# A change to a kernel

A Trainium2 kernel in raw Bass. Each change is traced through the code before it is run; then its result is given, and at the end why.

## The inputs

From the reference program:

~~~python
kernel_name = 'mk_sandwich_d1_jaxref_r4_401f01'
_drawn_inputs = setup_inputs
def setup_inputs(seed: int=0):
    np.random.seed(seed)
    _w = jnp.asarray
    def _L0_attn_setup():
        import jax, jax.numpy as jnp
        import numpy as np
        EMBED_DIM = 256
        NUM_HEADS = 16
        HEAD_DIM = EMBED_DIM // NUM_HEADS
        BATCH = 2
        SEQ = 512
        key = jax.random.key(seed)
        ks = jax.random.split(key, 9)
        f16 = jnp.float16
        def w(k):
            return (jax.random.normal(k, (EMBED_DIM, EMBED_DIM), dtype=jnp.float32) * 0.02).astype(f16)
        def b(k):
            return (jax.random.normal(k, (EMBED_DIM,), dtype=jnp.float32) * 0.02).astype(f16)
        hidden = (jax.random.normal(ks[0], (BATCH, SEQ, EMBED_DIM), dtype=jnp.float32) * 0.5).astype(f16)
        return {'hidden_states': hidden, 'wq': w(ks[1]), 'bq': b(ks[2]), 'wk': w(ks[3]), 'bk': b(ks[4]), 'wv': w(ks[5]), 'bv': b(ks[6]), 'wo': w(ks[7]), 'bo': b(ks[8])}
    _L0_attn_in = _L0_attn_setup()
    def _L0_ffn_setup():
        import jax, jax.numpy as jnp
        import numpy as np
        D, F, E, K = (256, 688, 8, 2)
        key = jax.random.key(seed)
        k0, k1, k2, k3, k4 = jax.random.split(key, 5)
        s = 0.02
        x = jax.random.normal(k0, (2, 128, D), jnp.float32)
        Ws = jax.random.normal(k1, (D, E), jnp.float32) * s
        bs = jnp.zeros((E,), jnp.float32)
        Wg = jax.random.normal(k2, (E, D, F), jnp.float32) * s
        Wu = jax.random.normal(k3, (E, D, F), jnp.float32) * s
        Wd = jax.random.normal(k4, (E, F, D), jnp.float32) * s
        return {'x': x, 'Ws': Ws, 'bs': bs, 'Wg': Wg, 'Wu': Wu, 'Wd': Wd}
    _L0_ffn_in = _L0_ffn_setup()
    _d = {'L0_attn_hidden_states': _L0_attn_in['hidden_states'], 'L0_attn_wq': _L0_attn_in['wq'], 'L0_attn_bq': _L0_attn_in['bq'], 'L0_attn_wk': _L0_attn_in['wk'], 'L0_attn_bk': _L0_attn_in['bk'], 'L0_attn_wv': _L0_attn_in['wv'], 'L0_attn_bv': _L0_attn_in['bv'], 'L0_attn_wo': _L0_attn_in['wo'], 'L0_attn_bo': _L0_attn_in['bo'], 'L0_ffn_Ws': _L0_ffn_in['Ws'], 'L0_ffn_bs': _L0_ffn_in['bs'], 'L0_ffn_Wg': _L0_ffn_in['Wg'], 'L0_ffn_Wu': _L0_ffn_in['Wu'], 'L0_ffn_Wd': _L0_ffn_in['Wd']}
    _x0 = _d['L0_attn_hidden_states']
    _d['L0_attn_hidden_states'] = jax.random.normal(jax.random.fold_in(jax.random.key(seed), 1), (8, 512, 256), dtype=_x0.dtype)
    del _x0
    return _d
def setup_inputs(seed=0):
    import zlib
    import numpy as np
    out = dict(_drawn_inputs(seed))
    spreads = {'L0_ffn_bs': (0.0, 0.1)}
    factors = {}
    for name, (base, spread) in spreads.items():
        noise = np.random.default_rng([zlib.crc32(name.encode()), seed]).standard_normal(out[name].shape)
        drawn = base * np.exp(spread * noise) if base else spread * noise
        out[name] = jnp.asarray(drawn.astype(out[name].dtype))
    for name, factor in factors.items():
        out[name] = (out[name] * factor).astype(out[name].dtype)
    return out
~~~

## The kernel

This version passes the check below. Parts that the changes do not touch are left out, as marked.

~~~python
from contextlib import ExitStack
import concourse.bass as bass
from concourse import mybir
ALU = mybir.AluOpType
ACT = mybir.ActivationFunctionType
AX = mybir.AxisListType
F32 = mybir.dt.float32
F16 = mybir.dt.float16
BF16 = mybir.dt.bfloat16
U32 = mybir.dt.uint32
P = 128
B, T, D = 8, 512, 256
H, HD = 16, 16
KD = D // P
QT = T // P
G, J = 4, 4
NT = B * QT
E, F = 8, 688
FC = -(-F // P)
FR = F - (FC - 1) * P
TILES_OF = ((0,), (1, 3), (2,))
FILLS = [(j, tiles) for tiles in TILES_OF for j in range(J)]
S_MERGED = [((j,), qt) for qt in (2, 3) for j in range(J)] + [(heads, qt) for qt in (1, 0) for heads in ((0, 1), (2, 3))]
S_FILLS = [((j + J // 2) % J, tiles) for tiles in ((2, 0), (1,), (3,)) for j in range(J)]
CUTS = len(TILES_OF)
NF = len(FILLS)
def width(key_tiles):
    return sum(T - P * kt for kt in key_tiles)
P_COL = {(kt, j): sum(width(tiles) for _, tiles in FILLS[:i]) + width(tiles[:m])
         for i, (j, tiles) in enumerate(FILLS) for m, kt in enumerate(tiles)}
P_COLS = sum(width(tiles) for _, tiles in FILLS)
TOP = 2
TS = 2 * P
REGION = B * T + TS
TILES = (TOP * B * T + E * (TS - 1)) // TS
SPARE_TILES = TILES - TOP * B * T // TS
ROWS = E * REGION + (SPARE_TILES + 1) * TS
RESULTS = B * T + (E + SPARE_TILES + 1) * TS
W = D + 4
FIRST_TILE = 4 * G + 2
M_MAX = B * T // TS
WOVEN = G * B - FIRST_TILE
EARLY_TILES = WOVEN + 7
HOT = 16
LATER_TILES = TILES - EARLY_TILES
GAP = TILES - WOVEN
CP = FC // 2
GU_UP = (FC - 1) * P
GU_LAST = 2 * GU_UP
GU = GU_LAST + P // 2 + FR
UP_ROWS = GU - GU_LAST
PV_LAG = 7
LN_EPS = 1e-5
LN_EPS16 = 2.0 ** -24 * 168
WSCALE = 256.0
HSCALE = 64.0
MASK = -10000.0
INV_SCALE = float(HD) ** 0.5
def hold(eng, sem, value, spare):
    eng.wait_ge(sem, value)
    eng.sem_inc(spare, 1)
class Chain:
    def __init__(self, eng, sem, spare):
        self.eng, self.sem, self.spare, self.base, self.n = eng, sem, spare, 0, 0
    def link(self, ins):
        ins.then_inc(self.sem, 1)
        self.n += 1
        hold(self.eng, self.sem, self.base + self.n, self.spare)
    def mark(self, ins):
        ins.then_inc(self.sem, 1)
        self.n += 1
    def settle(self):
        hold(self.eng, self.sem, self.base + self.n, self.spare)
    def rebase(self, base):
        self.base, self.n = base, 0
def build(nc, x, wq, wk, wv, wo, bq, bk, bv, bo, ws, bs, wg, wu, wd, out):
    x1_dram = nc.dram_tensor("x1_rows", [NT * P, D], F16).ap()
    xs_dram = nc.dram_tensor("dispatch_rows", [ROWS, W // 2], F32).ap()
    ys_dram = nc.dram_tensor("expert_rows", [RESULTS, D], F32).ap()
    outer = ExitStack()
    with outer:
        def sb(stack, name, shape, dt):
            return stack.enter_context(nc.sbuf_tensor(name, shape, dt))
        def sem(name):
            return outer.enter_context(nc.semaphore(name))
        spare = sem("spare")
        bank = [outer.enter_context(nc.psum_tensor(f"bank{i}", [P, 512], F32)) for i in range(8)]
        keep = {
            "ident": sb(outer, "ident", [P, P], F16),
            "gu": [sb(outer, f"gu_part{i}", [P, E * KD * GU], F16) for i in range(2)],
            "wd": [sb(outer, f"wd_part{i}", [P, E * FC * D], F16) for i in range(2)],
            "slot": sb(outer, "slot", [P, QT, TOP], U32),
            "rows": sb(outer, "rows", [P, QT, TOP, W // 2], F32),
            "scattered": sem("scattered"),
            "cleared": sem("cleared"),
            "fill": sb(outer, "fill", [P, E], F32),
            "next": sb(outer, "next", [P, E + 1], F32),
            "ys_early": sem("ys_early"),
            "table": sb(outer, "later_table", [P, 2, LATER_TILES], U32),
            "table_ready": sem("table_ready"),
        }
        program(nc, sb, sem, spare, bank, keep, x, wq, wk, wv, wo, bq, bk, bv, bo, ws, bs, wg, wu, wd,
                x1_dram, xs_dram, ys_dram, out)
    return nc
def scatter_rows(gp, keep, xs_dram, part, parts):
    n = TOP * QT
    for i in range(part * n // parts, (part + 1) * n // parts):
        t, r = i // TOP, i % TOP
        gp.indirect_dma_start(
            out=xs_dram[:, :], in_=keep["rows"][:, t, r, :], in_offset=None,
            out_offset=bass.IndirectOffsetOnAxis(ap=keep["slot"][:, t, r:r + 1], axis=0),
        ).then_inc(keep["scattered"], 16)
def program(nc, sb, sem, spare, bank, keep, x, wq, wk, wv, wo, bq, bk, bv, bo, ws, bs, wg, wu, wd,
            x1_dram, xs_dram, ys_dram, out):
    x_v = x.rearrange("b (t p) d -> b p t d", p=P)
    x1_v = x1_dram.rearrange("(b t p) d -> b p t d", t=QT, p=P)
    ident = keep["ident"]
    stack = ExitStack()
    with stack:
        wq_sb = sb(stack, "wq_sb", [P, KD, G, P], F16)
        wk_sb = sb(stack, "wk_sb", [P, KD, G, P], F16)
        wv_sb = sb(stack, "wv_sb", [P, KD, D], F16)
        wo_sb = sb(stack, "wo_sb", [P, KD, D], F16)
        bq16 = sb(stack, "bq16", [P, G], F16)
        bk16 = sb(stack, "bk16", [P, G], F16)
        bq_sb = sb(stack, "bq_sb", [P, G], F32)
        bk_sb = sb(stack, "bk_sb", [P, G], F32)
        bv_sb = sb(stack, "bv_sb", [P, D], F16)
        bo_sb = sb(stack, "bo_sb", [P, D], F16)
        ws_f = sb(stack, "ws_f", [P, KD, E], F32)
        ws_r = sb(stack, "ws_r", [P, KD, E], F32)
        ws_part = sb(stack, "ws_part", [P, KD, 3, E], BF16)
        bs_sb = sb(stack, "bs_sb", [P, E], F32)
        mask = sb(stack, "mask", [P, T], F16)
        before = sb(stack, "before", [P, P], F16)
        ones = sb(stack, "ones", [P, P], F16)
        xin = sb(stack, "tile_in", [P, TS // P, W // 2], F32)
        clear = xin[:, :, :].rearrange("p t w -> p (t w)")[:, 0:D]
        tile_xT = [sb(stack, f"tile_xT{j}", [P, KD, TS], F16) for j in range(2)]
        y_sb = sb(stack, "tile_y", [P, TS // P, D], F32)
        dest = [sb(stack, f"tile_dest{j}", [P, TS // P], U32) for j in range(2)]
        share = [sb(stack, f"tile_share{j}", [P, TS // P], F32) for j in range(2)]
        table = sb(stack, "tile_table", [P, 2, EARLY_TILES], U32)
        one8 = sb(stack, "one8_early", [P, E], F32)
        iota_t = sb(stack, "iota_t", [P, G], F32)
        iota_s = sb(stack, "iota_s", [P, G], F32)
        stock = sb(stack, "stock", [P, E], F32)
        whole = sb(stack, "whole", [P, E, G], F32)
        new = sb(stack, "new_tiles", [P, E], F32)
        cum = sb(stack, "cum_early", [P, E], F32)
        start_row = sb(stack, "start_row", [P, E], F32)
        past = sb(stack, "past_early", [P, G, E], F32)
        own = sb(stack, "own_early", [P, G], F32)
        mine = sb(stack, "mine", [P, G, E], F32)
        mine_row = sb(stack, "mine_row", [P, G, E], F32)
        rowf = sb(stack, "rowf_early", [P, G], F32)
        used = sb(stack, "used", [P, E], F32)
        power = sb(stack, "power", [P, QT], F32)
        iota8 = sb(stack, "iota8", [P, E], F32)
        x_sb = sb(stack, "x_sb", [P, QT, D], F16)
        xr_sb = sb(stack, "xr_sb", [P, QT, D], F16)
        xn = sb(stack, "xn", [P, QT, D], F16)
        xnT = sb(stack, "xnT", [P, KD, T], F16)
        qT = sb(stack, "qT", [P, G, T], F16)
        kT = sb(stack, "kT", [P, G, T], F16)
        va = sb(stack, "va", [P, G, QT, J, HD + 1], F16)
        v16 = sb(stack, "v16", [P, QT, J * HD], F16)
        nmax = sb(stack, "nmax", [P, 2, QT, P], F16)
        pT = sb(stack, "pT", [P, P_COLS], F16)
        gap_y = qT[:, 0:2, :].rearrange("p g t -> p (g t)").bitcast(F32).rearrange("p (t d) -> p t d", d=D)
        pads = pT[:, 0:E * (TS // P) * W].bitcast(F32).rearrange("p (e t w) -> p e t w", t=TS // P, w=W // 2)
        scratch = xnT[:, :, :].rearrange("p k t -> p (k t)").bitcast(F32)
        over, later_past, later_mine = [scratch[:, at:at + n] for at, n in (
            (0, E * M_MAX), (E * M_MAX, LATER_TILES * (E + 1)), (E * M_MAX + LATER_TILES * (E + 1), LATER_TILES * (E + 1)))]
        over = over.rearrange("p (e m) -> p e m", e=E)
        later_past, later_mine = [a.rearrange("p (i e) -> p i e", e=E + 1) for a in (later_past, later_mine)]
        small = xn[:, :, :].rearrange("p t d -> p (t d)").bitcast(F32)
        iota_m, iota_i, iota9, one9 = small[:, 0:16], small[:, 16:16 + LATER_TILES], small[:, 48:57], small[:, 64:73]
        count, later_tiles, later_cum, later_start = small[:, 80:88], small[:, 96:105], small[:, 112:121], small[:, 128:137]
        later_own, later_row, later_ownc = [small[:, at:at + LATER_TILES] for at in (144, 176, 208)]
        pad_ids = small[:, 240:240 + E * (TS // P)].rearrange("p (e t) -> p e t", e=E)
        fill_u = small[:, 256:256 + E].bitcast(U32)
        unused = sb(stack, "unused", [P, 2, T], F16)
        rden = sb(stack, "rden", [P, QT, J], F32)
        att = sb(stack, "att", [P, QT, D], F16)
        attT = sb(stack, "attT", [P, KD, T], F16)
        y = sb(stack, "y", [P, QT, D], F16)
        x1 = y
        stats = sb(stack, "stats", [P, QT, 6], F32)
        mv = sb(stack, "mv", [P, QT, 2], F16)
        veps = sb(stack, "veps", [P, QT], F16)
        std = sb(stack, "std", [P, QT], F16)
        mean = sb(stack, "mean", [P, QT], F32)
        rstd = sb(stack, "rstd", [P, QT], F32)
        stage = [sb(stack, f"stage{j}", [P, FC * D], F32) for j in range(2)]
        hid = stage[0][:, :].rearrange("p (c n) -> p c n", c=CP)
        h1, h2 = [stage[1][:, :].bitcast(F16)[:, part * FC * D:(part + 1) * FC * D].rearrange("p (c n) -> p c n", c=CP)
                  for part in range(2)]
        logit = sb(stack, "logit", [P, QT, E], F32)
        top = sb(stack, "top", [P, QT, E], F32)
        topi = sb(stack, "topi", [P, QT, E], U32)
        topf = sb(stack, "topf", [P, QT, TOP], F32)
        pick = [sb(stack, f"pick{r}", [P, QT, E], F32) for r in range(TOP)]
        both = sb(stack, "both", [P, QT, E], F16)
        dif = sb(stack, "dif", [P, QT], F32)
        e1 = sb(stack, "e1", [P, QT], F32)
        den = sb(stack, "den", [P, QT], F32)
        wts = sb(stack, "wts", [P, QT, TOP], F32)
        row = sb(stack, "row", [P, QT, E], F32)
        prow = [sb(stack, f"prow{r}", [P, QT, E], F32) for r in range(TOP)]
        slotf = sb(stack, "slotf", [P, QT, TOP], F32)
        rows16 = keep["rows"][:, :, :, :].bitcast(F16)
        slot, xn2 = keep["slot"], rows16[:, :, 0, 0:D]
        ids = sb(stack, "ids", [P, QT, TOP], F32)
        spare_ids = sb(stack, "spare_ids", [P, SPARE_TILES + 1, TS // P], F32)
        last_gu = [part[:, (E - 1) * KD * GU:E * KD * GU].rearrange("p (k c) -> p k c", k=KD) for part in keep["gu"]]
        last_wd = [part[:, (E - 1) * FC * D:E * FC * D] for part in keep["wd"]]
        alone = [part[:, k, T * m:T * (m + 1)] for part in last_gu for k in range(KD) for m in range(2)]
        alone += [part[:, T * m:T * (m + 1)] for part in last_wd for m in range(FC * D // T)]
        alone += [part[:, :, :].rearrange("p k t -> p (k t)") for part in tile_xT]
        k_alone = [alone[J * g:J * (g + 1)] for g in range(G)]
        S_BANK, ST_BANK = (bank[0], bank[1]), (bank[2], bank[3])
        PV_BANK, Q_BANK, K_BANK, M_BANK = bank[4], bank[5], bank[6], bank[7]
        X_BANK, Y_BANK, C_BANK = K_BANK, M_BANK, Q_BANK
# ... lines 225 to 227 left out
        OUT = PV_BANK[:, :].rearrange("p (t j c) -> p t j c", t=QT, j=J)
        LOGITS_OF = [bank_[:, 0:QT * E].rearrange("p (t e) -> p t e", t=QT) for bank_ in (K_BANK, C_BANK)]
        RANKS_OF = [bank_[:, 64:64 + QT * E].rearrange("p (t e) -> p t e", t=QT) for bank_ in (K_BANK, C_BANK)]
        TOTAL_OF = [bank_[:, 128:128 + E] for bank_ in (K_BANK, C_BANK)]
        TT = TS // P
        N = NT // TT
        PAIR = 2
# ... lines 235 to 332 left out
        LAST = G * B - 1
        EARLY_AT = ({"q": (1, 2), "k": (3, 4), "v": (5,), "max": (6, 7), "attT": (7, 8), "xnT": (10, 11)},
# ... lines 335 to 337 left out
        TILE_AT = ({"q": (1,), "k": (3,), "v": (5,), "max": (7,), "attT": (9,), "xnT": (11,)},
# ... lines 339 to 341 left out
        AT_TILE_T = 6
        AT_UP = {2 * c: c for c in range(FC)}
        AT_DOWN, AT_LATE_DOWN = {7: 0, 9: 1, 11: 2}, {1: 3, 3: 4, 5: 5}
        def steps(grp, what):
            return (EARLY_AT if grp < FIRST_TILE else TILE_AT)[grp % G].get(what, ())
        def evicted_at(grp, what):
            if grp >= FIRST_TILE:
                at = grp * NF + steps(grp, what)[-1]
                return at + 1 if what == "v" else at
            return grp * NF + {"q": 3, "k": 5, "v": 7, "max": 8, "attT": 9, "xnT": 11, "y0": 1, "y1": 3, "xn2T": 11}[what]
# ... lines 352 to 360 left out
        NAMES = ("q", "k", "v", "max", "attT", "xnT", "y0", "y1", "xn2T", "logits", "ranks")
        EVICT_AT = {}
# ... lines 363 to 366 left out
        PLAN_OF = [0] + [1 + n // G for n in range(EARLY_TILES - 1)]
        PLANNED = {p: [n for n in range(EARLY_TILES) if PLAN_OF[n] == p] for p in range(PLAN_OF[-1] + 1)}
        FIRST_PLAN = 3
        NB = CP + 1
        def gap_block(m, n):
            gate_bank, up_bank = S_BANK[(CP * m + min(n, CP - 1)) % 2], ST_BANK[(CP * m + min(n, CP - 1)) % 2]
            if n < CP - 1:
                return slice(0, P), n, slice(0, 2 * TS), gate_bank[:, :], up_bank[:, :]
            if n == CP - 1:
                return slice(0, P), n, slice(0, TS), gate_bank[:, 0:TS], gate_bank[:, TS:2 * TS]
            both = up_bank[:, 0:TS]
            return slice(0, FR), CP - 1, slice(TS, 2 * TS), both[0:FR, :], both[P // 2:P // 2 + FR, :]
        def y_of(n):
            return y_sb if n < WOVEN or (n - WOVEN) % 2 else gap_y
        VALUES_AT = {8: (0, 1), 9: (2, 3), 10: (4, 5), 11: (6,)}
        LATE_AT = {0: (7,), 2: (8, 9), 3: (10, 11)}
        AT_TAKE_ATT, AT_TAKE_V = 4, 7
        AT_NEXT_NORM = ((0, 0), (0, 1), (0, 1), (0, 5), (0, 6))
        AT_FINISH = ((1, 4), (1, 5), (1, 6), (1, 7), (1, 10), (1, 11), (2, 1), (2, 2), (2, 3), (2, 4), (2, 7), (2, 8))
        AT_PLAN = ((0, 8), (0, 9), (0, 10), (0, 11))
        AT_ROUTE = ((3, 2), (3, 3), (3, 3), (3, 4), (3, 5), (3, 6))
        AT_SLOTS = ((3, 10), (3, 10), (3, 11), (3, 11))
        AT_SCATTER = ((0, None), (0, 1), (1, None), (2, None))
        HOME = {"q": 0, "max": 0, "k": 1, "y0": 1, "logits": 1, "ranks": 1, "v": 2, "attT": 2, "xnT": 2, "y1": 2,
                "xn2T": 2}
        TAIL_HOME = {"attT": 0, "y0": 1, "y1": 0, "xn2T": 0, "logits": 1, "ranks": 1}
        def uses_of():
            use, count = {}, [0, 0, 0]
            def add(what, of, home):
                use[what, of] = (home, count[home])
                count[home] += 1
# ... lines 398 to 411 left out
        USE, EARLY_USES = uses_of()
        MISC = (Q_BANK, K_BANK, M_BANK)
        FILLED, TAKEN = (q_filled, k_filled, m_filled), (q_taken, k_taken, m_taken)
        def wait_filled(eng, key):
            home, n = USE[key]
            eng.wait_ge(FILLED[home], n + 1)
        def wait_taken(eng, key):
            home, n = USE[key]
            eng.wait_ge(TAKEN[home], n + 1)
        def filled(key):
            return FILLED[USE[key][0]]
        def taken(key):
            return TAKEN[USE[key][0]]
        def misc(key):
            return MISC[USE[key][0]]
        PIECES = 3 * E
        EARLY = 4
        HELD = 3 * (E - 1)
        PIECES_OF = [2] * G + [1] * (2 * G + 1) + [0] * (G - 1) + [2, 1]
        LAST_PIECES = len(PIECES_OF) - 1
        PIECES_AT = {(grp // G, grp % G): tuple(range(EARLY + sum(PIECES_OF[:grp]), EARLY + sum(PIECES_OF[:grp + 1])))
                     for grp in range(G * B)}
        POOLED = tuple(range(EARLY)) + tuple(PIECES_AT[0, g][0] for g in range(G))
        LOW_RANK = [sum((m in POOLED) == (n in POOLED) for m in range(n)) for n in range(PIECES)]
        HIGH_AT = (6, 0, 5, 6)
        LOW_AT = ((8, 9), (2, 3), (7, 8), (8, 9))
        CLEARS = 2 * G
        def stage_of(n):
            which = n % 3
            if which == 1:
                return stage[n % 2][:, :]
            return stage[n % 2][:, 0:KD * F]
        def landed(n):
            return sum(16 * (4 if m % 3 == 1 else 1) for m in range(n % 2, n + 1, 2))
        def places(n, part):
            e, which = n // 3, n % 3
            if which == 1:
                return ((keep["wd"][part][:, e * (FC * D):(e + 1) * (FC * D)], stage_of(n)),)
            dst = keep["gu"][part][:, e * (KD * GU):(e + 1) * (KD * GU)].rearrange("p (k c) -> p k c", k=KD)
            src = stage_of(n).rearrange("p (k f) -> p k f", k=KD)
            at, last_at = (0, GU_LAST) if which == 0 else (GU_UP, GU_LAST + P // 2)
            return ((dst[:, :, at:at + GU_UP], src[:, :, 0:GU_UP]),
                    (dst[:, :, last_at:last_at + FR], src[:, :, GU_UP:F]))
        with nc.Block() as block:
            @block.sync
            def _(sp):
                def load_x(dst, b, signal):
                    sp.dma_start(dst[:, :, :], x_v[b, :, :, :]).then_inc(signal, 16)
# ... lines 460 to 464 left out
                        st = stage[n % 2]
                        sp.dma_start(st[:, 0:(FC - 1) * D].rearrange("p (c d) -> p c d", c=FC - 1),
                                     wd[e, 0:(FC - 1) * P, :].rearrange("(c p) d -> p c d", p=P)).then_inc(signal, 16)
                        for at, rows in ((0, FR), (FR, P // 2 - FR), (P // 2, FR)):
                            sp.dma_start(st[at:at + rows, (FC - 1) * D:FC * D],
                                         wd[e, (FC - 1) * P:(FC - 1) * P + rows, :]).then_inc(signal, 16)
                    else:
                        sp.dma_start(stage_of(n).rearrange("p (k f) -> p k f", k=KD),
                                     (wg, None, wu)[which][e, :, :].rearrange("(k p) f -> p k f", p=P)
                                     ).then_inc(signal, 16)
                def load_tile(n):
                    sp.wait_ge(plan_ready, PLAN_OF[n] + 1)
                    sp.wait_ge(keep["scattered"], 16 * TOP * QT * (PLAN_OF[n] + 2))
                    if n:
                        sp.wait_ge(tile_xT_mm, n)
                        sp.wait_ge(tile_taken, n)
                    else:
                        sp.wait_ge(keep["cleared"], 16 * CLEARS)
                    row = sp.value_load(table[0:1, 0, n:n + 1], min_val=0, max_val=ROWS - TS)
                    sp.dma_start(xin[:, :, :], xs_dram[bass.ds(row, TS), :].rearrange("(t p) d -> p t d", p=P)
                                 ).then_inc(tile_in, 16)
                def tile_behind(grp):
                    n = grp + 2 - FIRST_TILE
                    if 0 <= n < EARLY_TILES:
                        load_tile(n)
                def spread_k(of):
                    if of >= HOT + 2:
                        return
                    if of >= G:
                        sp.wait_ge(st_mm, NF * (of - G + 1))
                    wait_taken(sp, ("k", of))
                    for j in range(J):
                        sp.dma_start(k_alone[of % G][j][32 * j:32 * j + 32, :], kT[32 * j:32 * j + 32, of % G, :]
                                     ).then_inc(alone_in[of % G], 16)
                def batch(b):
                    def pieces(g):
                        for n in PIECES_AT[b, g]:
                            if n + 2 < PIECES:
                                load_piece(n + 2)
                    def clear_rows(g):
                        n = G * b + g - 2 * G
                        if 0 <= n < CLEARS:
                            rows = RESULTS // CLEARS
                            sp.wait_ge(const_ready, 1)
                            sp.dma_start(ys_dram[n * rows:(n + 1) * rows, :].rearrange("(n p) d -> p n d", p=P),
                                         clear.unsqueeze(1).broadcast_to([P, rows // P, D])
                                         ).then_inc(keep["cleared"], 16)
                    spread_k(G * b + 3)
                    pieces(0)
                    tile_behind(G * b)
                    if b < B - 2:
                        sp.wait_ge(xn_ready, b + 2)
                        load_x(x_sb, b + 2, x_in)
                    clear_rows(0)
                    spread_k(G * b + 4)
                    pieces(1)
                    tile_behind(G * b + 1)
                    if b:
                        sp.wait_ge(x1_ready, b)
                        sp.dma_start(x1_v[b - 1, :, :, :], x1[:, :, :]).then_inc(x1_out, 16)
                    load_x(xr_sb, b, xr_in)
                    clear_rows(1)
                    spread_k(G * b + 5)
                    pieces(2)
                    tile_behind(G * b + 2)
                    clear_rows(2)
                    spread_k(G * b + 6)
                    pieces(3)
                    tile_behind(G * b + 3)
                    clear_rows(3)
                sp.sem_inc(x1_out, 16)
                load_x(x_sb, 0, x_in)
                for dst, src in ((wq_sb[:, :, :, :], wq), (wk_sb[:, :, :, :], wk), (wv_sb[:, :, :], wv),
                                 (wo_sb[:, :, :], wo), (bq16[:, :], bq), (bk16[:, :], bk),
                                 (bv_sb[:, :], bv.partition_broadcast(P)),
                                 (bo_sb[:, :], bo.partition_broadcast(P)),
                                 (ws_f[:, :, :], ws.rearrange("(k p) e -> p k e", p=P)),
                                 (bs_sb[:, :], bs.partition_broadcast(P))):
                    sp.dma_start(dst, src).then_inc(w_in, 16)
                load_piece(0)
                sp.wait_ge(zero_ready, 1)
                load_piece(1)
                sp.wait_ge(xn_ready, 1)
                load_x(x_sb, 1, x_in)
                sp.wait_ge(spare_ready, 1)
                sp.dma_start(xs_dram[E * REGION:, :].rearrange("(e p t) w -> p e (t w)", p=P, t=TS // P),
                             spares.bitcast(F32).rearrange("p e t w -> p e (t w)")).then_inc(zeros_out, 16)
                sp.wait_ge(alone_zero, 2)
                for of in range(G - 1):
                    spread_k(of)
                for n in range(2, EARLY + 2):
                    load_piece(n)
                for b in range(B):
                    batch(b)
                def load_later(n):
                    at = n - EARLY_TILES
                    if at == 0:
                        sp.wait_ge(zeros_out, 16)
                        sp.wait_ge(keep["table_ready"], 1)
                        sp.wait_ge(padded, 16 * E)
                        sp.wait_ge(keep["scattered"], 16 * TOP * QT * B)
                    sp.wait_ge(tile_xT_mm, n)
                    sp.wait_ge(tile_taken, n)
                    row = sp.value_load(keep["table"][0:1, 0, at:at + 1], min_val=0, max_val=ROWS - TS)
                    sp.dma_start(xin[:, :, :], xs_dram[bass.ds(row, TS), :].rearrange("(t p) d -> p t d", p=P)
                                 ).then_inc(tile_in, 16)
                for n in range(WOVEN + 2, EARLY_TILES):
                    load_tile(n)
                    if n == WOVEN + 3:
                        sp.wait_ge(x1_ready, B)
                        sp.dma_start(x1_v[B - 1, :, :, :], x1[:, :, :]).then_inc(x1_out, 16)
                sp.wait_ge(pad_ready, 1)
                for e in range(E):
                    row = sp.value_load(fill_u[0:1, e:e + 1], min_val=0, max_val=ROWS - TS)
                    sp.dma_start(xs_dram[bass.ds(row, TS), :].rearrange("(p t) w -> p (t w)", p=P),
                                 pads[:, e, :, :].rearrange("p t w -> p (t w)")).then_inc(padded, 16)
                for n in range(EARLY_TILES, TILES):
                    load_later(n)
                    if n == EARLY_TILES:
                        sp.wait_ge(x1_out, 16 * B + 16)
                        first = 0
                        for home, rows in zip(x1_homes, X1_ROWS):
                            sp.dma_start(home.rearrange("p (t d) -> p t d", d=D), x1_rows_v[:, first:first + rows, :]
                                         ).then_inc(x1_in, 16)
                            first += rows
                sp.wait_ge(keep["cleared"], 16 * CLEARS)
                sp.wait_ge(keep["ys_early"], 32 * TILES)
                for n in range(N):
                    sp.dma_start(ys[:, n, :, :], ys_v[n, :, :, :]).then_inc(ys_in[n], 16)
                for n in range(N):
                    if n < N - PAIR:
                        sp.wait_ge(fin, n + 1)
                    else:
                        sp.wait_ge(last_fin, n - (N - PAIR) + 1)
                    sp.dma_start(out_v[n, :, :, :], ys[:, n, :, :]).then_inc(stored, 16)
                sp.wait_ge(stored, 16 * N)
            @block.gpsimd
            def _(pool):
                gp = nc.gpsimd
                def rsqrt(n):
                    pool.wait_ge(veps_ready, n + 1)
                    gp.tensor_tensor(std[:, :], veps[:, :], power[:, :], ALU.pow).then_inc(std_ready, 1)
                ch = Chain(pool, pool_const, spare)
                ch.link(gp.memset(power[:, :], 0.5))
                ch.link(gp.memset(ones[:, :], 1.0))
                ch.link(gp.memset(clear, 0.0))
                any_f = dict(allow_small_or_imprecise_dtypes=True)
                ch.link(gp.memset(ident[:, :], 0.0))
                ch.link(gp.affine_select(out=ident[:, :], in_=ident[:, :], compare_op=ALU.not_equal, fill=1.0,
                                         base=0, pattern=[[-1, P]], channel_multiplier=1))
                pool.sem_inc(ident_ready, 1)
                ch.link(gp.iota(spare_ids[:, :, :], [[TS, SPARE_TILES + 1], [1, TS // P]],
                                base=B * T + E * TS, channel_multiplier=TS // P, **any_f))
                ch.link(gp.iota(ids[:, :, :], [[P, QT], [0, TOP]], base=0, channel_multiplier=1, **any_f))
                pool.sem_inc(ids_ready, 1)
                for part in keep["gu"]:
                    ch.link(gp.memset(part[:, :].rearrange("p (r c) -> p r c", c=GU)[:, :, GU_LAST + FR:GU_LAST + P // 2],
                                      0.0))
                ch.link(gp.memset(before[:, :], 0.0))
                ch.link(gp.affine_select(out=before[:, :], in_=before[:, :], compare_op=ALU.is_ge, fill=1.0,
                                         base=0, pattern=[[-1, P]], channel_multiplier=1))
                rsqrt(0)
                ch.link(gp.iota(iota8[:, :], [[1, E]], base=0, channel_multiplier=0,
                                allow_small_or_imprecise_dtypes=True))
                ch.link(gp.iota(keep["fill"][:, :], [[REGION, E]], base=0, channel_multiplier=0,
                                allow_small_or_imprecise_dtypes=True))
                ch.link(gp.iota(keep["next"][:, :], [[REGION, E + 1]], base=0, channel_multiplier=0,
                                allow_small_or_imprecise_dtypes=True))
                ch.link(gp.memset(one8[:, :], 1.0))
                ch.link(gp.iota(iota_t[:, :], [[TS, G]], base=TS, channel_multiplier=0, **any_f))
                ch.link(gp.iota(iota_s[:, :], [[1, G]], base=0, channel_multiplier=0, **any_f))
                ch.link(gp.memset(mask[:, :], 0.0))
                diagonal = mask[:, T - P:T]
                ch.link(gp.affine_select(out=diagonal, in_=diagonal, compare_op=ALU.is_ge,
                                         fill=MASK * INV_SCALE, base=0, pattern=[[-1, P]], channel_multiplier=1))
                for g in range(G):
                    last = gp.memset(va[:, g, :, :, HD:HD + 1], 1.0)
                    if g < G - 1:
                        ch.link(last)
                last.then_inc(const_ready, 1)
                def low_part(n):
                    pool.wait_ge(scaled_ready, LOW_RANK[n] + 1)
                    for (dst, src), (high, _) in zip(places(n, 1), places(n, 0)):
                        last = gp.tensor_tensor(dst, src, high, ALU.subtract)
                    last.then_inc(pool_low, 1)
                def cut(grp, c):
                    pool.wait_ge(p_ready, NF * grp + J * (c + 1) + 2)
                    tiles = TILES_OF[c]
                    at = P_COL[tiles[0], 0]
                    banks = pT[:, at:at + J * width(tiles)].rearrange("p (j n) -> p j n", j=J)
                    for kt in tiles:
                        at = P_COL[kt, 0] - P_COL[tiles[0], 0]
                        diagonal = banks[:, :, at:at + P]
                        last = gp.affine_select(out=diagonal, in_=diagonal, compare_op=ALU.is_ge, fill=0.0, base=0,
                                                pattern=[[0, J], [1, P]], channel_multiplier=-1)
                    last.then_inc(cut_ready, 1)
                def take_tile(n):
                    pool.wait_ge(tile_in, 16 * n + 16)
                    if n >= 2:
                        pool.wait_ge(tile_y_ready, n - 1)
                        pool.wait_ge(keep["ys_early"], 32 * (n - 1))
                    gp.tensor_copy(dest[n % 2][:, :], xin[:, :, :].bitcast(U32)[:, :, D // 2])
                    gp.tensor_scalar(share[n % 2][:, :], xin[:, :, D // 2 + 1], 1.0 / (WSCALE * HSCALE), None, ALU.mult
                                     ).then_inc(tile_taken, 1)
                def tile_low(n, m):
                    pool.wait_ge(h1_ready, 4 * n + m + 1)
                    cols = slice(0, 2 * TS) if m < CP - 1 else slice(0, TS)
                    gp.tensor_tensor(h2[:, m, cols], hid[:, m, cols], h1[:, m, cols], ALU.subtract
                                     ).then_inc(h2_ready, 1)
                def store_tile(n):
                    pool.wait_ge(tile_y_ready, n + 1)
                    if n:
                        pool.wait_ge(keep["ys_early"], 32 * n)
                    else:
                        pool.wait_ge(keep["cleared"], 16 * CLEARS)
                    for t in range(TS // P):
                        gp.indirect_dma_start(
                            out=ys_dram[:, :], in_=y_of(n)[:, t, :], in_offset=None,
                            out_offset=bass.IndirectOffsetOnAxis(ap=dest[n % 2][:, t:t + 1], axis=0),
                            compute_op=ALU.add,
                        ).then_inc(keep["ys_early"], 16)
                def batch(b):
                    first, in_last, scattering = b == 0, b == B - 1, b >= 2
                    for g in range(G):
                        if scattering and g == 0:
                            pool.wait_ge(slot_ready, b - 1)
                            pool.wait_ge(copy_ready, b - 1)
                        if scattering and (g, None) in AT_SCATTER:
                            scatter_rows(gp, keep, xs_dram, AT_SCATTER.index((g, None)), len(AT_SCATTER))
                        for c in range(CUTS):
                            at = (g, c)
                            if at == (0, 0) and not in_last:
                                rsqrt(1 if first else 3 * b - 1)
                            if at == (1, 1) and not first:
                                rsqrt(3 * b - (1 if in_last else 0))
                            if at == (2, 0) and not first:
                                rsqrt(3 * b + 1 - (1 if in_last else 0))
                            cut(G * b + g, c)
                            n = G * b + g - FIRST_TILE
                            if n >= 0:
                                tile_low(n, c)
                            if n >= 1 and c == 0:
                                store_tile(n - 1)
                            if n >= -1 and c == 1:
                                take_tile(n + 1)
                            if first and c == 0:
                                low_part(PIECES_AT[b, g][0])
                            if at in AT_SCATTER and scattering:
                                scatter_rows(gp, keep, xs_dram, AT_SCATTER.index(at), len(AT_SCATTER))
                for n in range(EARLY):
                    low_part(n)
                for b in range(B):
                    batch(b)
                store_tile(WOVEN - 1)
                pool.wait_ge(slot_ready, B - 1)
                pool.wait_ge(copy_ready, B - 1)
                scatter_rows(gp, keep, xs_dram, 0, 2)
                take_tile(WOVEN + 1)
                scatter_rows(gp, keep, xs_dram, 1, 2)
                rsqrt(3 * B - 2)
                store_tile(WOVEN)
                take_tile(WOVEN + 2)
                rsqrt(3 * B - 1)
                store_tile(WOVEN + 1)
                pool.wait_ge(pv_mm, NF * (G * B + 1))
                gp.memset(pads, 0.0).then_inc(later_consts, 1)
                take_tile(WOVEN + 3)
                pool.wait_ge(xn_ready, B)
                wait_filled(pool, ("xnT", B - 1))
                gp.iota(iota_m, [[TS, M_MAX]], base=0, channel_multiplier=0, **any_f).then_inc(later_consts, 1)
                gp.iota(iota_i, [[1, LATER_TILES]], base=0, channel_multiplier=0, **any_f).then_inc(later_consts, 1)
                gp.iota(iota9, [[1, E + 1]], base=0, channel_multiplier=0, **any_f).then_inc(later_consts, 1)
                gp.memset(one9, 1.0).then_inc(later_consts, 1)
                gp.iota(pad_ids, [[TS, E], [1, TS // P]], base=B * T, channel_multiplier=TS // P, **any_f
                        ).then_inc(later_consts, 1)
                gp.memset(eps[:, :], LN_EPS).then_inc(eps_ready, 1)
                store_tile(WOVEN + 2)
                take_tile(WOVEN + 4)
                store_tile(WOVEN + 3)
                take_tile(WOVEN + 5)
                pool.wait_ge(slot_ready, B)
                pool.wait_ge(copy_ready, B)
                scatter_rows(gp, keep, xs_dram, 0, 2)
                store_tile(WOVEN + 4)
                scatter_rows(gp, keep, xs_dram, 1, 2)
                take_tile(WOVEN + 6)
                for n in range(WOVEN + 5, TILES):
                    store_tile(n)
                    if n + 2 < TILES:
                        take_tile(n + 2)
                pool.wait_ge(x1_in, 16 * len(x1_homes))
                for n in range(N - PAIR):
                    pool.wait_ge(nrm_ready, n + 1)
                    gp.tensor_tensor(ys[:, n, :, :], ys[:, n, :, :], x1_of[n], ALU.add).then_inc(fin, 1)
            @block.scalar
            def _(act):
                sc = nc.scalar
                act.wait_ge(w_in, 16 * 10)
                sc.activation(bq_sb[:, :], bq16[:, :], ACT.Copy).then_inc(bias_ready, 1)
                sc.activation(bk_sb[:, :], bk16[:, :], ACT.Copy).then_inc(bias_ready, 1)
                act.wait_ge(bias_ready, 2)
                def rows_view(key):
                    return (C16 if USE[key][0] == 0 else M16).rearrange("p (k t) -> p k t", k=KD)
                def evict(what, of):
                    key = (what, of)
                    if what == "y0" and of:
                        act.wait_ge(x1_out, 16 * of + 16)
                        act.wait_ge(xn2_ready, of)
                    wait_filled(act, key)
                    if what == "xnT":
                        last = sc.activation(xnT[:, :, :], rows_view(key), ACT.Copy)
                    elif what in ("attT", "xn2T"):
                        last = sc.activation(attT[:, :, :], rows_view(key), ACT.Copy)
                    elif what == "q":
                        last = sc.activation(qT[:, of % G, :], misc(key)[:, :], ACT.Identity,
                                             bias=bq_sb[:, of % G:of % G + 1])
                    elif what == "k":
                        last = sc.activation(kT[:, of % G, :], misc(key)[:, :], ACT.Identity,
                                             bias=bk_sb[:, of % G:of % G + 1])
                    elif what == "v":
                        if of:
                            act.wait_ge(v_out, of)
                        last = sc.activation(v16[:, :, :].rearrange("p t c -> p (t c)"), misc(key)[:, 0:QT * J * HD], ACT.Copy)
                    elif what == "max":
                        last = sc.activation(qT[:, of % G, :], misc(key)[:, :], ACT.Copy)
                    else:
                        half = int(what[1])
                        last = sc.activation(y[:, 2 * half:2 * half + 2, :],
                                             misc(key)[:, :].rearrange("p (t d) -> p t d", t=2), ACT.Copy)
                    last.then_inc(taken(key), 1)
                def high_part(n):
                    if n == HELD:
                        act.wait_ge(st_mm, NF * HOT)
                        act.wait_ge(s_mm, NF * (HOT + 2))
                    act.wait_ge(piece_in[n % 2], landed(n))
                    for dst, src in places(n, 0):
                        last = sc.activation(dst, src, ACT.Copy, scale=WSCALE)
                    last.then_inc(hi_ready, 1)
                def scale_stage(n):
                    act.wait_ge(hi_ready, n + 1)
                    sc.activation(stage_of(n), stage_of(n), ACT.Copy, scale=WSCALE).then_inc(scaled_ready, 1)
                def copy_rows(b):
                    act.wait_ge(xn2_ready, b + 1)
                    sc.activation(rows16[:, :, 1, 0:D], xn2, ACT.Copy).then_inc(copy_ready, 1)
                def take_tile_xT(n):
                    act.wait_ge(tile_xT_mm, n + 1)
                    if n >= WOVEN + 2:
                        act.wait_ge(gap_up, NB * (n - WOVEN - 1))
                    elif n >= 2:
                        act.wait_ge(up_mm, FC * (n - 1))
                    sc.activation(tile_xT[n % 2][:, :, :], TILE_XT16.rearrange("p (k t) -> p k t", k=KD), ACT.Copy
                                  ).then_inc(tile_xT_out, 1)
                def tanh(n, c):
                    rows, cols = slice(0, P if c < FC - 1 else FR), slice(TS * (c % 2), TS * (c % 2) + TS)
                    act.wait_ge(up_mm, FC * n + c + 1)
                    if n == 0 and c == 0:
                        act.wait_ge(pool_low, len(POOLED))
                        act.wait_ge(dve_low, PIECES - len(POOLED))
                    if n and c < FC - 1:
                        act.wait_ge(h2_ready, CP * (n - 1) + c // 2 + 1)
                    if n and c == FC - 1:
# ... lines 826 to 851 left out
                def weight(b):
                    act.wait_ge(dif_ready, b + 1)
                    sc.activation(e1[:, :], dif[:, :], ACT.Exp).then_inc(e1_ready, 1)
# ... lines 855 to 913 left out
                def high(m, n):
                    rows, c, cols, _, _ = gap_block(m, n)
                    act.wait_ge(gap_hid, NB * m + n + 1)
                    if m:
                        act.wait_ge(gap_down, m)
                    else:
                        act.wait_ge(down_mm, CP * WOVEN)
                    sc.activation(h1[rows, c, cols], hid[rows, c, cols], ACT.Copy).then_inc(gap_h1, 1)
# ... lines 922 to 946 left out
                def root(m):
                    lo = PAIR * m
                    act.wait_ge(var3_ready, lo + PAIR)
                    sc.activation(std3[:, lo:lo + PAIR, :], mv3[:, lo:lo + PAIR, :, 1], ACT.Sqrt, bias=eps[:, 0:1]
                                  ).then_inc(std3_ready, 1)
                def normalise(m):
                    act.wait_ge(shift_ready, m + 1)
                    for n in range(PAIR * m, PAIR * m + PAIR):
                        for t in range(TT):
                            last = sc.activation(ys[:, n, t, :], ys[:, n, t, :], ACT.Identity,
                                                 bias=shift[:, n, t:t + 1], scale=rstd3[:, n, t:t + 1])
                        last.then_inc(nrm_ready, 1)
# ... lines 959 to 963 left out
            def _(dve):
# ... lines 965 to 975 left out
                HALVES = (range(QT // 2), range(QT // 2, QT))
                def norm_stats(src, half):
                    for t in HALVES[half]:
                        last = v.bn_stats(stats[:, t, :], src[:, t, :])
                    if half:
                        ch.mark(last)
                def norm_moments(n):
                    ch.settle()
                    for t in range(QT):
                        last = v.bn_aggr(mv[:, t, :], stats[:, t, :])
                    last.then_inc(var_ready, 1)
                    hold(dve, var_ready, n + 1, spare)
                    v.tensor_scalar(veps[:, :], mv[:, :, 1], LN_EPS16, None, ALU.add).then_inc(veps_ready, 1)
                    v.tensor_copy(mean[:, :], mv[:, :, 0]).then_inc(mean_ready, 1)
# ... lines 990 to 999 left out
                def bias_v(grp):
                    key = ("v", grp)
                    wait_taken(dve, key)
                    g = grp % G
                    bias = bv_sb[:, 64 * g:64 * (g + 1)].rearrange("p (j d) -> p j d", j=J)
                    v.tensor_tensor(va[:, g, :, :, 0:HD], v16[:, :, :].rearrange("p t (j d) -> p t j d", j=J),
                                    bias.unsqueeze(1).broadcast_to([P, QT, J, HD]), ALU.add).then_inc(v_out, 1)
                def merged_maxima(grp, g, i):
                    heads, qt = S_MERGED[i]
                    n, j = P * (qt + 1), heads[0]
                    dve.wait_ge(s_mm, NF * grp + i + 1)
                    columns = nmax[:, g % 2, qt, :].rearrange("p (j c) -> p j c", j=J)[:, j:j + len(heads), HD:HD + 1]
                    v.tensor_reduce(columns, S_BANK[i % 2][:, 0:n * len(heads)].rearrange("p (j n) -> p j n", n=n),
                                    AX.X, ALU.max, negate=True).then_inc(s_max, 1)
# ... lines 1014 to 1028 left out
                def take_att(grp, g):
                    dve.wait_ge(pv_mm, NF * (grp + 2))
                    o = PV_BANK[:, :].rearrange("p (t j c) -> p t j c", t=QT, j=J)
                    ch.link(v.reciprocal(rden[:, :, :], o[:, :, :, HD]))
                    v.tensor_tensor(att[:, :, 64 * g:64 * (g + 1)].rearrange("p t (j d) -> p t j d", j=J), o[:, :, :, 0:HD],
                                    rden[:, :, :].unsqueeze(3).broadcast_to([P, QT, J, HD]), ALU.mult).then_inc(att_out, 1)
                def bias_y(b):
                    wait_taken(dve, ("y0", b))
                    wait_taken(dve, ("y1", b))
                    v.tensor_tensor(y[:, :, :], y[:, :, :], bo_sb[:, :].unsqueeze(1).broadcast_to([P, QT, D]), ALU.add
                                    ).then_inc(y16_ready, 1)
                def add_x(b):
                    ch.settle()
                    dve.wait_ge(xr_in, 16 * b + 16)
                    dve.wait_ge(x1_out, 16 * b + 16)
                    v.tensor_tensor(x1[:, :, :], xr_sb[:, :, :], y[:, :, :], ALU.add).then_inc(x1_ready, 1)
# ... lines 1045 to 1126 left out
                        v.tensor_copy(keep["rows"][:, :, :, :].bitcast(U32)[:, :, :, D // 2], ids[:, :, :])
                        v.tensor_copy(keep["rows"][:, :, :, D // 2 + 1], wts[:, :, :]
                                      ).then_inc(slot_ready, 1)
# ... lines 1130 to 1176 left out
                def gate(n, c):
                    rows, cols = slice(0, P if c < FC - 1 else FR), slice(TS * (c % 2), TS * (c % 2) + TS)
                    dve.wait_ge(tanh_ready, FC * n + c + 1)
                    v.scalar_tensor_tensor(hid[rows, c // 2, cols], hid[rows, c // 2, cols], 1.0, X_BANK[rows, 0:TS],
                                           ALU.add, ALU.mult).then_inc(gate_ready, 1)
                def product(n, c):
                    rows, cols = slice(0, P if c < FC - 1 else FR), slice(TS * (c % 2), TS * (c % 2) + TS)
                    other = X_BANK[:, TS:2 * TS] if c < FC - 1 else X_BANK[P // 2:P // 2 + FR, 0:TS]
                    dve.wait_ge(gate_ready, FC * n + c + 1)
                    v.scalar_tensor_tensor(hid[rows, c // 2, cols], other, 0.5 * HSCALE / WSCALE / WSCALE,
                                           hid[rows, c // 2, cols], ALU.mult, ALU.mult).then_inc(hid_ready, 1)
                def tile_last_low(n):
                    dve.wait_ge(h1_ready, 4 * n + 4)
                    cols = slice(TS, 2 * TS)
                    v.tensor_tensor(h1[P // 2:P // 2 + FR, CP - 1, cols], hid[0:FR, CP - 1, cols],
                                    h1[0:FR, CP - 1, cols], ALU.subtract).then_inc(low_ready, 1)
# ... lines 1193 to 1279 left out
                def hidden(m, n):
                    rows, c, cols, _, other = gap_block(m, n)
                    dve.wait_ge(gap_silu, NB * m + n + 1)
                    v.scalar_tensor_tensor(hid[rows, c, cols], other, HSCALE / WSCALE, hid[rows, c, cols],
                                           ALU.mult, ALU.mult).then_inc(gap_hid, 1)
                def low(m, n):
                    rows, c, cols, _, _ = gap_block(m, n)
                    dve.wait_ge(gap_h1, NB * m + n + 1)
                    target = h2[rows, c, cols] if n < NB - 1 else h1[P // 2:P // 2 + FR, c, cols]
                    v.tensor_tensor(target, hid[rows, c, cols], h1[rows, c, cols], ALU.subtract).then_inc(gap_h2, 1)
# ... lines 1290 to 1355 left out
                def moments(n):
                    dve.wait_ge(ys_in[n], 16)
                    for t in range(TT):
                        last = v.bn_stats(stats3[:, n, t, :], ys[:, n, t, :])
                    last.then_inc(stats3_ready, 1)
                def variance(n):
                    dve.wait_ge(stats3_ready, n + 1)
                    for t in range(TT):
                        last = v.bn_aggr(mv3[:, n, t, :], stats3[:, n, t, :])
                    last.then_inc(var3_ready, 1)
                def inverse(m):
                    lo = PAIR * m
                    dve.wait_ge(std3_ready, m + 1)
                    v.reciprocal(rstd3[:, lo:lo + PAIR, :], std3[:, lo:lo + PAIR, :]).then_inc(inverse_ready, 1)
                def offset(m):
                    lo = PAIR * m
                    dve.wait_ge(inverse_ready, m + 1)
                    v.scalar_tensor_tensor(shift[:, lo:lo + PAIR, :], mv3[:, lo:lo + PAIR, :, 0], -1.0,
                                           rstd3[:, lo:lo + PAIR, :], ALU.mult, ALU.mult).then_inc(shift_ready, 1)
# ... lines 1375 to 1398 left out
                def wait_free(key):
                    home, n = USE[key]
                    if n:
                        pe.wait_ge(TAKEN[home], n)
# ... lines 1403 to 1412 left out
                def project(key, weights, halves):
                    if 0 in halves:
                        wait_free(key)
                    for k in halves:
                        last = mm(misc(key)[:, :], weights[:, k, key[1] % G, :], xnT[:, k, :],
                                  start=(k == 0), stop=(k == KD - 1))
                    if KD - 1 in halves:
                        last.then_inc(filled(key), 1)
# ... lines 1421 to 1557 left out
                def expert_of(n):
                    if n < EARLY_TILES:
                        pe.wait_ge(plan_ready, PLAN_OF[n] + 1)
                        return pe.value_load(table[0:1, 1, n:n + 1], min_val=0, max_val=E - 1)
                    pe.wait_ge(keep["table_ready"], 1)
                    at = n - EARLY_TILES
                    return pe.value_load(keep["table"][0:1, 1, at:at + 1], min_val=0, max_val=E - 1)
# ... lines 1565 to 1632 left out
                def first_scores(grp):
                    pe.wait_ge(alone_in[grp], 16 * J)
                    for i in range(NF):
                        n = NF * grp + i
                        if n >= 2:
                            pe.wait_ge(s_max, n - 1)
                        scores_merged(grp, i)
# ... lines 1640 to 1730 left out
_OUT = ("out_0", (B, T, D), "float32")
def kernel(**inputs):
# ... lines 1733 to 1736 left out
    def by_head(w):
        w = w.T.reshape(KD, P, G, J, HD)
        r = np.zeros((KD, P, G, J, 32), w.dtype)
        r[..., :HD] = w
        return np.ascontiguousarray(r.reshape(KD, P, G, P).transpose(1, 0, 2, 3))
    def bias_by_head(b, fill):
        r = np.zeros((G, J, 32), b.dtype)
        r[..., :HD] = b.reshape(G, J, HD)
        r[..., HD] = fill
        return np.ascontiguousarray(r.reshape(G, P).T)
    def by_slice(w):
        return np.ascontiguousarray(w.T.reshape(KD, P, D).transpose(1, 0, 2))
# ... lines 1749 to 1758 left out
    args = [nc.dram_tensor(k, v.shape, mybir.dt.from_np(v.dtype), kind="ExternalInput").ap()
            for k, v in arrays.items()]
    out = nc.dram_tensor(_OUT[0], _OUT[1], mybir.dt.from_np(np.dtype(_OUT[2])), kind="ExternalOutput").ap()
# ... lines 1762 to 1765 left out
~~~

## The check

Each version is built for the chip and then run in the instruction-level simulator with its race detector on. The run must end, and the outputs must be finite and agree with the reference within bounds. A version can fail by a data race, a semaphore race, a deadlock, NaN or inf, wrong values, a read of memory that it has not written, or a refusal by the build. The simulator fills memory that was never written with NaN and refuses most reads of bytes that still belong to an earlier tile.

## Change 1, to the kernel above

~~~diff
--- before.py
+++ after.py
@@ -36,7 +36,7 @@
 SPARE_TILES = TILES - TOP * B * T // TS
 ROWS = E * REGION + (SPARE_TILES + 1) * TS
 RESULTS = B * T + (E + SPARE_TILES + 1) * TS
-W = D + 4
+W = D + 32
 FIRST_TILE = 4 * G + 2
 M_MAX = B * T // TS
 WOVEN = G * B - FIRST_TILE
@@ -642,6 +642,7 @@
                     if g < G - 1:
                         ch.link(last)
                 last.then_inc(const_ready, 1)
+                ch.link(gp.memset(keep["rows"][:, :, :, D // 2 + 2:W // 2], 0.0))
                 def low_part(n):
                     pool.wait_ge(scaled_ready, LOW_RANK[n] + 1)
                     for (dst, src), (high, _) in zip(places(n, 1), places(n, 0)):
~~~

### Trace

1. Hunk 1 sets `W` from 260 to 288, so `W // 2` goes from 130 to 144 F32. It touches `xs_dram`, `keep["rows"]`, `xin` with its view `clear`, `pads` and, in partly hidden lines, `spares`. Hunk 2 adds a GpSimd memset of `keep["rows"][:, :, :, 130:144]`, linked on `pool_const`, after the increment of `const_ready`.

2. Space comes first. `rows` is 4·2·144·4 = 4608 bytes (was 4160) and `xin` is 2·144·4 = 1152 (was 1040), so growth is 560 bytes per partition. For the outer tensors, GU = 1280+64+48 = 1392. The two gu parts are 89088, the wd parts 49152, ident 256, slot 32, rows 4608, and fill, next and later_table 212: 143348 in all.

3. The stack adds, in code order:
   - weights and biases through bs_sb, 7472: 150820
   - mask, before, ones, 1536: 152356
   - xin 1152, tile_xT 2048, y_sb 2048, dest and share 32, table 168: 157804
   - small planning tensors, 816: 158620
   - x_sb to xnT, 8192; qT and kT, 8192: 175004
   - va 2176, v16 512, nmax 2048, pT 10240, unused 2048: 192028
   - rden 64, att, attT, y 6144, norm statistics 160: 198396
   - stage 12288: 210684
   - router tensors 1232, ids and spare_ids 96: 212012

   The Trainium skill's SBUF page gives about 208 KiB usable. That leaves about 800 bytes. Rounding every small tensor up to 32 bytes would add about 468, still leaving about 350. An allocation in the omitted range 235 to 332 cannot be counted. The late tensors (`eps`, written only after `xn_ready` and `xnT` waits) look like views on retired space, but that is not shown.

4. Do the overlays still fit? `pads` takes 8·2·288 = 4608 F16 columns of `pT`. `P_COLS` is 4·(512+384+256+128) = 5120, so it fits. The F32 bitcast gives 2304 = 8·2·144, matching the rearrange. `clear` takes 256 of 288 flattened F32 columns, so the view holds.

5. Are the wider `pads` safe in time? The memset waits `pv_mm` at `NF * (G * B + 1)`, before which the last attention product must read `pT`; its extra 448 columns are inside that same tensor. The stores wait `pad_ready`, and `load_later` waits `padded` at `16 * E` before the later x1 loads. The whole view is zeroed, so its fourteen extra words per row are written.

6. `spares` has (7+1)·2·288 = 4608 F16 elements. Its definition and fill are left out; the printed DMA requires a width equal to `xs_dram`'s and uses the symbolic shape `p e t w`. Its home cannot be checked, so some uncertainty stays.

7. Who writes the new row columns before the scatter? The DVE writes words 128 and 129, and the row halves occupy F16 columns 0:256, words 0 to 127. The new memset writes 130:144 for all four t and both r, exactly the remainder. Offsets are disjoint from every printed writer, so repeated batches need no new order against DVE or ScalarE.

8. Is the memset complete before the indirect DMA reads it? `ch.link` increments `pool_const` and `hold` waits for it on the Pool queue. The scatter is issued later on that queue, beyond that wait. The DMA page asks for a completion wait rather than queue order, and this line supplies one.

9. Does the chain count survive? In the `va` loop g = 0, 1, 2 are linked; g = 3 increments only `const_ready` and leaves `ch.n` alone. The new link raises `n` by one with its own increment, so the wait is reachable and exact. `const_ready` still becomes 1 after the last `va` memset, before the added wait, so no cycle arises.

10. The memset operand is F32 SBUF, shape [128,4,2,14], start byte 520, aligned to 4. GpSimd may write SBUF, and no PSUM is involved.

11. Row traffic: scatter sends 144 words into rows of 144; `load_tile` reads [256,144] into `xin` [128,2,144]. `take_tile` selects words 128 and 129 by `D`, not by `W`, so identifiers and shares are unchanged. Extra words are zeros. Row counts, table bounds and `RESULTS` do not depend on `W`, and DMA increments stay at 16.

12. The riskiest new access is the scatter of words 130 to 143, closed by the linked memset of `D // 2 + 2:W // 2`. The remaining risks are the tight space and the hidden home of `spares`. No printed line fails, so a pass is forecast.

Verdict before the run: it passes the check (chance of passing: 80 in 100).

### Result

The version passed the check. It also gave the right result on a Trainium2 chip.

## Why change 1 passed

A near version read memory that it had not written, or went out of bounds:

~~~text
RuntimeError: Attempt to read data for sbuf tensor rows (id: 12) accessed memory that's partially uninitialized
~~~

From that version to this one:

~~~diff
--- before.py
+++ after.py
@@ -643,4 +643,5 @@
                         ch.link(last)
                 last.then_inc(const_ready, 1)
+                ch.link(gp.memset(keep["rows"][:, :, :, D // 2 + 2:W // 2], 0.0))
                 def low_part(n):
                     pool.wait_ge(scaled_ready, LOW_RANK[n] + 1)
~~~

The easiest break is the payload buffer. With `W = D + 32`, `scatter_rows` sends `keep["rows"][:, t, r, :]`, now 144 F32 words per row. The writers known from the printed code fill fewer: the view `xn2`, which is `rows16[:, :, 0, 0:D]` and whose writer is left out, and the copy into `rows16[:, :, 1, 0:D]` cover words 0 to 127, and the two DVE copies write words 128 and 129. In the kernel before the change `W // 2` was 130, so these writers covered the whole row. Now words 130 to 143 need their own writer, and `ch.link(gp.memset(keep["rows"][:, :, :, D // 2 + 2:W // 2], 0.0))` is it, for every t and r.

The near version differs by that one line. Its message says a read of `sbuf tensor rows` met memory that is `partially uninitialized`. It names no instruction; the reader is likely the `indirect_dma_start` in `scatter_rows`. The rule is the check's, and the message reports its breach: all bytes that such a DMA reads must have been written, used later or not.

Order holds too: `link` increments `pool_const` and `hold` waits for it on the Pool queue before any scatter is issued. Later writers touch other words, so one memset serves every batch. The run on the chip was also right.

The trace in hindsight. The forecast was right. Step 7 decided it: it counted the printed writers against the 144 words and found the memset covering exactly 130 to 143; step 8 closed the completion order. No step's conclusion is false, but step 8 stretches its source: the DMA page's rule is about a DMA that reads what an earlier DMA wrote, while here a Pool memset is the writer, for which the GPSIMD page says that completion gates only what waits on the instruction's semaphore. The totals recount: 143348, then 212012, leaving about 800 bytes, and 468 bytes of rounding to 32. The near version's message confirms the need for the memset. Step 3 rested on a hidden range and on a guess that `eps` is a view; step 5 partly on unprinted attention code; step 6 left the home of `spares` open. The pass settles for this version that space sufficed and that `spares` held the wider rows.

To carry over. When a row gains padding words that a whole-row DMA reads, list every writer of the source buffer by word range, and check that the new words are written, and that write waited for, before the DMA is issued.
